# A change to a kernel

A Trainium2 kernel in raw Bass. Each change is traced through the code before it is run; then its result is given, and at the end why.

## The inputs

From the reference program:

~~~python
kernel_name = 'mk_perceiver_d1_seqx_r4_75b70d'
~~~

The reference program's inputs, by name, type and shape:

~~~text
x: float32 [2, 256, 512]
ctx_2048: float32 [2, 4096, 512]
mask_BxSx4224_bf0: bool [2, 256, 1056]
L0_xattn_wq: float32 [512, 512]
L0_xattn_wk: float32 [512, 512]
L0_xattn_wv: float32 [512, 512]
L0_xattn_wo: float32 [512, 512]
L0_attn_wq: float32 [512, 512]
L0_attn_wk: float32 [512, 512]
L0_attn_wv: float32 [512, 512]
L0_attn_wo: float32 [512, 512]
L0_attn_fq1_w: float32 [32, 32]
L0_attn_fq1_b: float32 [32]
L0_attn_fq2_w: float32 [32, 32]
L0_attn_fq2_b: float32 [32]
L0_attn_fk1_w: float32 [32, 32]
L0_attn_fk1_b: float32 [32]
L0_attn_fk2_w: float32 [32, 32]
L0_attn_fk2_b: float32 [32]
L0_attn_norm_w: float32 [32]
L0_ffn_w_gate: float32 [2048, 512]
L0_ffn_w_up: float32 [2048, 512]
L0_ffn_w_down: float32 [512, 2048]
~~~

## The kernel

This version passes the check below. Parts that the changes do not touch are left out, as marked.

~~~python
import concourse.bass as bass
from concourse import mybir
from contextlib import ExitStack
import numpy as np
B, L, D = 2, 256, 512
KV = 4096
HEADS, DK = 16, 32
FF = 2048
P = 128
QT = L // P
T4 = B * QT
DC = D // P
CH = 512
KT = CH // P
# ... lines 15 to 17 left out
LN_EPS = 1e-5
Q_EPS = 1e-5
RMS_EPS = 1e-5
XSCALE = float(D) ** -0.5
LSCALE = float(DK) ** -0.5
# ... lines 23 to 28 stand in the diff
                    w_gate, w_up, w_down, out):
    fp32 = mybir.dt.float32
    f32r = mybir.dt.float32r
    bf16 = mybir.dt.bfloat16
# ... lines 33 to 43 left out
    with es:
        def sb(name, shape, dt):
            return es.enter_context(nc.sbuf_tensor(name, shape, dt))
        def sem(name):
            return es.enter_context(nc.semaphore(name))
# ... lines 49 to 51 left out
        def raw(ap):
            return ap.bitcast(fp32)
        Q_SLOT, KN_SLOT, VN_SLOT, HT_SLOT, W0_SLOT, W1_SLOT = range(6)
        qT = slot(Q_SLOT)
        knT = slot(KN_SLOT)
        vn = slot(VN_SLOT)
        hT = slot(HT_SLOT)
        w0 = slot(W0_SLOT)
        w1 = slot(W1_SLOT)
        kT = slot(HT_SLOT)
        vbuf = [slot(KN_SLOT), slot(VN_SLOT)]
        pT = [w0[0][:, :, 0:256], w0[1][:, :, 0:256]]
        x_sb = sb("x_sb", [P, T4, D], fp32)
        stage = sb("stage", [P, 2, KT, D], fp32)
        wst = sb("wst", [P, 4, 4 * D], fp32)
        acc = sb("acc", [P, T4, D], fp32)
# ... lines 68 to 78 stand in the diff
        mv = sb("mv", [P, T4, 2], fp32)
        vare = sb("vare", [P, T4], fp32)
        rstd = sb("rstd", [P, T4], fp32)
        mhalf = sb("mhalf", [P, T4], fp32)
        nmc = sb("nmc", [P, QT], fp32)
        nmax = sb("nmax", [P, B, 2, QT], fp32)
        mbias = sb("mbias", [P, QT], fp32)
        mdiff = sb("mdiff", [P, 2, QT], fp32)
        alpha = sb("alpha", [P, 2, QT], fp32)
        rsum = sb("rsum", [P, 2, QT], fp32)
        lsum = sb("lsum", [P, B, QT], fp32)
        lres = sb("lres", [P, B, QT], fp32)
        asum = sb("asum", [P, UNITS], fp32)
        wmean = sb("wmean", [P, 3], fp32)
        wtot = sb("wtot", [P, 3], fp32)
        thr = sb("thr", [P, 2, 3], fp32)
# ... lines 95 to 100 stand in the diff
        amax = sb("amax", [P, T4], fp32)
        qsc = sb("qsc", [P, T4], fp32)
        rsc = sb("rsc", [P, T4], fp32)
        zmax = sb("zmax", [P, 4, T4], fp32)
        ps = es.enter_context(nc.psum_tensor("ps", [P, 8, 512], fp32))
        half = [ps[:, 0:4, :], ps[:, 4:8, :]]
        S = ps[:, 4:6, :]
        PV = ps[:, 6:8, :]
        TPb = ps[:, 0:2, :].rearrange("p a (k q) -> p (a k) q", q=256)
        def bank16(n):
            return ps[:, n:n + 2, :].rearrange("p a n -> p (a n)").bitcast(bf16)
        consts_loaded = sem("consts_loaded")
        x_loaded = [sem(f"x_loaded{n}") for n in range(T4)]
        small_loaded = sem("small_loaded")
        w_loaded = [sem(f"w_loaded{n}") for n in range(4)]
# ... lines 116 to 124 left out
        full = sem("full")
        hi_done = sem("hi_done")
        lo_done = sem("lo_done")
# ... lines 128 to 153 left out
        acc_done = sem("acc_done")
        lrec = sem("lrec")
        a_norm = sem("a_norm")
        x_upd = sem("x_upd")
# ... lines 158 to 169 stand in the diff
        ls_lo = sem("ls_lo")
# ... lines 171 to 176 stand in the diff
        o_norm = sem("o_norm")
        o_hi = sem("o_hi")
        o_lo = sem("o_lo")
        q_amax = sem("q_amax")
# ... lines 181 to 207 left out
        XSRC = [wst[:, n, :].rearrange("p (t d) -> p t d", t=4) for n in range(4)]
        h_sb = acc
        T, PA, PB, PX, U = "transpose", "product, transposed", "product", "product into x", "unit"
        R1 = [(T, XSRC[0], None, w0),
              (T, h_sb, None, hT),
              (T, XSRC[1], None, w1),
              (PA, w0, hT, qT),
              (T, XSRC[2], None, w0),
              (PA, w1, hT, knT),
              (PB, hT, w0, vn),
              (T, XSRC[3], None, w1)]
        R2 = [(T, XSRC[0], None, qT),
              (U, 10, None, None),
              (T, acc, None, kT),
              (T, XSRC[1], None, knT),
              (T, XSRC[2], None, w0),
              (PX, kT, w1, None),
              (U, 11, None, None),
# ... lines 226 to 240 stand in the diff
            return sum(1 if r[0] == U else 4 for r in ROUNDS[:n])
        def splits_before(n):
            return sum(4 for r in ROUNDS[:n] if r[0] in (T, PA, PB))
        def xupds_before(n):
            return sum(4 for r in ROUNDS[:n] if r[0] == PX)
        def banks_free(pe, n, m):
            if n >= 2:
                kind, unit = ROUNDS[n - 2][:2]
                if kind == U:
                    pe.wait_ge(ffn_ev, unit + 1)
                elif kind == PX:
                    pe.wait_ge(x_upd, xupds_before(n - 2) + m + 1)
                else:
                    pe.wait_ge(lo_done, splits_before(n - 2) + m + 1)
        def split(pe, n):
            pe.wait_ge(lo_done, splits_before(n + 1))
        def round_pe(pe, n, tile_ready=None):
            kind, a, b, _ = ROUNDS[n]
            dst = half[n % 2]
            if kind == U:
                banks_free(pe, n, 3)
                for blk in range(16):
                    last = nc.tensor.transpose(bank16(4 * (n % 2))[:, blk * P:(blk + 1) * P],
                                               tern[:, a % 2, blk * P:(blk + 1) * P], identb[:, :])
                last.then_inc(full, 1)
            elif kind == T and tile_ready is not None:
                done, before = tile_ready
                for t in range(T4):
                    pe.wait_ge(done, before + t + 1)
                    for c in range(DC):
                        if t == 0:
                            banks_free(pe, n, c)
                        last = nc.tensor.transpose(dst[:, c, t * P:(t + 1) * P], a[:, t, c * P:(c + 1) * P], ident)
                        if t == T4 - 1:
                            last.then_inc(full, 1)
            elif kind == T:
                for c in range(DC):
                    banks_free(pe, n, c)
                    for t in range(4):
                        last = nc.tensor.transpose(dst[:, c, t * P:(t + 1) * P], a[:, t, c * P:(c + 1) * P],
                                                   ident)
                    last.then_inc(full, 1)
            else:
                for m in range(4):
                    banks_free(pe, n, m)
                    for c in range(DC):
                        for j, (u, v) in enumerate(((0, 0), (0, 1), (1, 0))):
                            last = nc.tensor.matmul(dst[:, m, :], a[u][:, c, m * P:(m + 1) * P], b[v][:, c, :],
                                                    start=(c == 0 and j == 0), stop=(c == DC - 1 and j == 2))
                    last.then_inc(full, 1)
        def round_act(act, n):
            kind, a, _, dst = ROUNDS[n]
            if kind == PX:
                return
            if kind == U:
                act.wait_ge(full, fulls_before(n) + 1)
                nc.scalar.activation(wt8[:, a, :], bank16(4 * (n % 2)), ACT.Copy, saturate=False).then_inc(ffn_ev, 1)
                return
            for m in range(4):
                act.wait_ge(full, fulls_before(n) + m + 1)
                nc.scalar.copy(dst[0][:, m, :], half[n % 2][:, m, :]).then_inc(hi_done, 1)
        def round_dve(dve, n):
            kind, _, _, dst = ROUNDS[n]
            if kind in (U, PX):
                return
            for m in range(4):
                dve.wait_ge(hi_done, splits_before(n) + m + 1)
                nc.vector.tensor_tensor(dst[1][:, m, :], half[n % 2][:, m, :], raw(dst[0][:, m, :]), ALU.subtract)\
                    .then_inc(lo_done, 1)
# ... lines 310 to 313 left out
        def layer_norm(dve, which, n=None, done=None):
            def normalise(t):
                dve.wait_ge(ln_rs, T4 * which + t + 1)
                nc.vector.tensor_scalar(h_sb[:, t, :], x_sb[:, t, :], mv[:, t, 0:1], rstd[:, t:t + 1],
                                        ALU.subtract, ALU.mult).then_inc(h_ready, 1)
            for t in range(T4):
                if which == 0:
                    dve.wait_ge(x_loaded[t], 16)
                else:
                    dve.wait_ge(full, fulls_before(n) + t + 1)
                    nc.vector.tensor_tensor(x_sb[:, t, :], x_sb[:, t, :], half[n % 2][:, t, :], ALU.add).then_inc(x_upd, 1)
                    dve.wait_ge(x_upd, T4 * (which - 1) + t + 1)
                nc.vector.bn_stats(bn[:, t, :], x_sb[:, t, :]).then_inc(ln_bn, 1)
                dve.wait_ge(ln_bn, T4 * which + t + 1)
                nc.vector.bn_aggr(mv[:, t, :], bn[:, t, :]).then_inc(ln_mv, 1)
                dve.wait_ge(ln_mv, T4 * which + t + 1)
                nc.vector.tensor_scalar(vare[:, t:t + 1], mv[:, t, 1:2], LN_EPS, None, ALU.add).then_inc(ln_ve, 1)
                if t:
                    normalise(t - 1)
            normalise(T4 - 1)
# ... lines 334 to 349 left out
        def butterfly(eng, t, s, lo, hi, done):
            w = 8 >> s
            src, dst = ((Y0[t % 2], Y1), (Y1, Y0[t % 2]))[s % 2]
            src = src.rearrange("p (a two w n) -> p a two w n", two=2, w=w, n=P)[:, :, :, :, lo:hi]
            dst = dst.rearrange("p (a two w n) -> p a two w n", two=2, w=w, n=P)[:, :, :, :, lo:hi]
            eng.tensor_tensor(dst[:, :, 0, :, :], src[:, :, 0, :, :], src[:, :, 1, :, :], ALU.add).then_inc(done, 1)
            eng.tensor_tensor(dst[:, :, 1, :, :], src[:, :, 0, :, :], src[:, :, 1, :, :], ALU.subtract).then_inc(done, 1)
        @block.sync
        def _(sp):
            for t in range(T4):
                sp.dma_start(x_sb[:, t, :], x_v[:, t, :]).then_inc(x_loaded[t], 16)
            for n, w in enumerate((xwq, xwk, xwv, xwo)):
                sp.dma_start(XSRC[n], w.rearrange("(t p) d -> p t d", p=P)).then_inc(w_loaded[n], 16)
                if n == 0:
                    sp.dma_start(cst[:, :], consts).then_inc(consts_loaded, 16)
# ... lines 365 to 370 left out
            def load_unit(j):
                if j < 4:
                    sp.wait_ge(full, fulls_before((1, 3, 5, 8)[j]))
                else:
                    sp.wait_ge(ffn_tern, j - 3)
                sp.dma_start(wst[:, j % 4, :].rearrange("p (t h) -> p t h", h=unit_v[j].shape[2]), unit_v[j])\
                    .then_inc(w_loaded[j % 4], 16)
# ... lines 378 to 387 left out
            for n, w in enumerate((awq, awk, awv, awo)):
                sp.wait_ge(ffn_tern, 9 + n)
                sp.dma_start(XSRC[n], w.rearrange("(t p) d -> p t d", p=P)).then_inc(w_loaded[n], 16)
# ... lines 391 to 395 left out
        def _(pool):
            nc.gpsimd.memset(fwn[:, :, :], 0.0).then_inc(pool_init, 1)
# ... lines 398 to 401 left out
            for f, (w, bias) in enumerate(((fq1_w, fq1_b), (fq2_w, fq2_b), (fk1_w, fk1_b), (fk2_w, fk2_b))):
                for m in range(4):
                    pool.dma_start(fwn[32 * m:32 * m + 32, f, 32 * m:32 * m + 32], w).then_inc(small_loaded, 16)
                    pool.dma_start(fb[32 * m:32 * m + 32, f:f + 1], bias.rearrange("(p a) -> p a", a=1))\
                        .then_inc(small_loaded, 16)
            for m in range(4):
                pool.dma_start(nwc[32 * m:32 * m + 32, :], norm_w.rearrange("(p a) -> p a", a=1)).then_inc(small_loaded, 16)
            def value_low(k, par):
                pool.wait_ge(v_hi, k + 1)
                nc.gpsimd.tensor_tensor(vbuf[par][1], stage[:, par, :, :], raw(vbuf[par][0]), ALU.subtract)\
                    .then_inc(v_lo, 1)
            with pool.Fori(0, B * CPB // 2) as i:
# ... lines 414 to 419 stand in the diff
                    if s == 0:
                        pool.wait_ge(y_copied, t + 1)
                    if 4 * t + s:
                        pool.wait_ge(bfly_p, 2 * (4 * t + s))
                    butterfly(nc.gpsimd, t, s, VCOLS, P, bfly_p)
        @block.tensor
        def _(pe):
            pe.wait_ge(consts_loaded, 16)
            for n in range(N1):
                if n in (0, 2, 4, 7):
                    pe.wait_ge(w_loaded[(0, 2, 4, 7).index(n)], 16)
                if n in (3, 5, 6):
                    split(pe, {3: 1, 5: 2, 6: 4}[n])
                round_pe(pe, n, tile_ready=(h_ready, 0) if n == 1 else None)
            PASS = ((0, 0), (0, 1), (1, 0))
# ... lines 435 to 478 left out
            def totals(n):
                pe.wait_ge(pool_init, 3)
                pe.wait_ge(ffn_abs, 4 * (n + 1))
                nc.tensor.matmul(ps[:, 4, 0:UNITS], ones[:, :], asum[:, :], start=True, stop=True).then_inc(ffn_tot, 1)
# ... lines 483 to 527 left out
            step(1, 15, 1, last_chunk=True, unit=9)
            pe.wait_ge(pT_lo, NSTEP)
            pe.wait_ge(acc_done, NSTEP - 1)
            pe.wait_ge(v_lo, B * CPB)
            weigh(vbuf[1], KT, 0)
# ... lines 533 to 602 stand in the diff
                    last = nc.tensor.transpose(bank16(0)[:, c * 512 + t * P:c * 512 + (t + 1) * P],
                                               hq[:, t, c * P:(c + 1) * P], identb[:, :])
            last.then_inc(hqT_full, 1)
            pe.wait_ge(diag_ready, T4)
            for t in range(T4):
                last = nc.tensor.matmul(ps[:, 2, t * P:(t + 1) * P], ones[:, :], probs[:, 1, t * P:(t + 1) * P],
# ... lines 609 to 647 left out
        def _(act):
            for n in range(N1):
                round_act(act, n)
            def magnitudes(j, place, loaded, spare=0):
                act.wait_ge(w_loaded[place], loaded)
# ... lines 653 to 658 left out
            def value_high(k, par, load, waited):
                act.wait_ge(ctx_loaded[par], load)
                act.wait_ge(pv_done, waited)
                nc.scalar.copy(vbuf[par][0], stage[:, par, :, :]).then_inc(v_hi, 1)
            def softmax(g, par, n):
                act.wait_ge(bias_ready, g + 1)
                for q in range(QT):
                    last = nc.scalar.activation(probs[:, q, 0:n], S[:, q, 0:n], ACT.Exp, bias=mbias[:, q:q + 1],
                                                scale=XSCALE, accum_out=rsum[:, par, q:q + 1])
                last.then_inc(probs_ready, 1)
                act.wait_ge(diff_ready, g + 1)
                nc.scalar.activation(alpha[:, par, :], mdiff[:, par, :], ACT.Exp, scale=XSCALE).then_inc(alpha_ready, 1)
            def keys_high(k):
                act.wait_ge(kT_full, k + 1)
                for s in range(2):
                    nc.scalar.copy(kT[0][:, 2 * s:2 * s + 2, :], half[0][:, 2 * s:2 * s + 2, :]).then_inc(kT_hi, 1)
            def probs_high(g, kts):
                act.wait_ge(pT_full, g + 1)
                nc.scalar.copy(pT[0][:, 0:kts, :], TPb[:, 0:kts, :]).then_inc(pT_hi, 1)
# ... lines 678 to 713 left out
            step(11, 1, 96, 12, unit=6, mags=(10, 2, 64))
            step(12, 0, 112, 13, unit=7, mags=(11, 3, 64))
            step(13, 1, 112, 14)
            step(14, 0, 128, 15, unit=8)
# ... lines 718 to 758 stand in the diff
            act.wait_ge(rb_full, 1)
            nc.scalar.copy(rb, ps[:, 2, :]).then_inc(rb_done, 1)
            for i in range(FC):
                act.wait_ge(g_scaled, i + 1)
                nc.scalar.activation(stage[:, 1, i % 4, :], gsc[:, i % 4, :], ACT.Silu).then_inc(g_act, 1)
            def transform_in(t):
# ... lines 765 to 769 left out
                nc.scalar.copy(Y0[t % 2], half[0].rearrange("p a n -> p (a n)")).then_inc(y_copied, 1)
            transform_in(0)
            for t in range(T4):
# ... lines 773 to 780 left out
                nc.scalar.copy(zT, bank16(4).rearrange("p (i n) -> p i n", i=FC)).then_inc(zT_done, 1)
        @block.vector
        def _(dve):
# ... lines 784 to 786 left out
            nc.vector.tensor_copy(identb[:, :], ident).then_inc(inits, 1)
# ... lines 788 to 791 left out
            nc.vector.memset(epsc[:, :], RMS_EPS).then_inc(inits, 1)
            nc.vector.memset(rndc[:, :], ROUND).then_inc(inits, 1)
            dve.wait_ge(full, fulls_before(2))
            nc.vector.memset(acc[:, :, :], 0.0).then_inc(inits, 1)
            dve.wait_ge(inits, 7)
            def thresholds(n):
# ... lines 798 to 801 left out
                nc.vector.tensor_scalar(wmean[:, :], wtot[:, :], 1.0 / (FF * D), Q_EPS, ALU.mult, ALU.max).then_inc(ffn_mean, 1)
                dve.wait_ge(ffn_mean, n + 1)
                nc.vector.tensor_scalar(thr[:, 0, :], wmean[:, :], 0.5, None, ALU.mult).then_inc(ffn_thr, 1)
                nc.vector.tensor_scalar(thr[:, 1, :], wmean[:, :], -0.5, None, ALU.mult).then_inc(ffn_thr, 1)
# ... lines 806 to 817 left out
            def running_max(b, g, par, old, n):
# ... lines 819 to 823 left out
                nc.vector.tensor_scalar(mbias[:, :], nmax[:, b, par, :], XSCALE, None, ALU.mult).then_inc(bias_ready, 1)
# ... lines 825 to 832 left out
            def accumulate(b, g, par):
                dve.wait_ge(alpha_ready, g + 1)
                nc.vector.tensor_tensor(lsum[:, b, :], lsum[:, b, :], alpha[:, par, :], ALU.mult).then_inc(lscaled, 1)
                dve.wait_ge(lscaled, 2 * g + 1)
                nc.vector.tensor_tensor(lsum[:, b, :], lsum[:, b, :], rsum[:, par, :], ALU.add).then_inc(lscaled, 1)
# ... lines 838 to 857 left out
            def normalise(b):
                nc.vector.reciprocal(lres[:, b, :], lsum[:, b, :]).then_inc(lrec, 1)
# ... lines 860 to 878 left out
            def running_max_(b, g, par, old, n):
# ... lines 880 to 884 left out
                nc.vector.tensor_scalar(mbias[:, :], nmax[:, b, par, :], XSCALE, None, ALU.mult).then_inc(bias_ready, 1)
# ... lines 886 to 900 left out
            normalise(0)
            step(1, 14, 0, unit=(8, 2, 0, 0))
            step(1, 15, 1, more=False, unit=(9, 2, 1, 1))
            ternary(10, 2, 2, 0)
# ... lines 905 to 953 stand in the diff
            nc.vector.tensor_scalar(rsc[:, :], amax[:, :], Q_EPS, 1.0 / QB, ALU.max, ALU.mult).then_inc(q_clip, 1)
            dve.wait_ge(q_clip, 1)
            nc.vector.reciprocal(qsc[:, :], rsc[:, :]).then_inc(q_rec, 1)
            dve.wait_ge(q_rec, 1)
            for t in range(T4):
                nc.vector.tensor_scalar(h_sb[:, t, :], h_sb[:, t, :], qsc[:, t:t + 1], ROUND, ALU.mult, ALU.add).then_inc(q_rnd, 1)
            for t in range(T4):
                dve.wait_ge(q_rnd, t + 1)
                nc.vector.tensor_scalar(hq[:, t, :], h_sb[:, t, :], ROUND, QB - 1, ALU.subtract, ALU.min).then_inc(hq_ready, 1)
            for t in range(T4):
                nc.vector.tensor_scalar(probs[:, 1, t * P:(t + 1) * P], ident, rsc[:, t:t + 1], wmean[:, 0:1], ALU.mult,
                                        ALU.mult).then_inc(diag_ready, 1)
            dve.wait_ge(rb_done, 1)
            for i in range(FC + 1):
                if i < FC:
# ... lines 969 to 971 left out
                    nc.vector.tensor_tensor(gsc[:, i % 4, :], ps[:, 2 * (i % 4), :], rb, ALU.mult).then_inc(g_scaled, 1)
# ... lines 973 to 977 left out
            nc.vector.tensor_scalar(zmax[:, 3, :], rsc[:, :], wmean[:, 1:2], float(FF) ** -0.5, ALU.mult, ALU.mult).then_inc(z_t, 1)
            dve.wait_ge(z_t, 1)
            def finish(t):
                dve.wait_ge(dn_full, t + 1)
                nc.vector.scalar_tensor_tensor(out=x_sb[:, t, :], in0=ps[:, 6 + t % 2, :], scalar=zmax[:, 1, t:t + 1],
                                               in1=x_sb[:, t, :], op0=ALU.mult, op1=ALU.add).then_inc(y_out, 1)
            for t in range(T4):
# ... lines 985 to 997 left out
                nc.vector.reciprocal(zmax[:, 2, t:t + 1], zmax[:, 1, t:t + 1]).then_inc(z_amax, 1)
# ... lines 999 to 1001 left out
                nc.vector.tensor_scalar(zmax[:, 1, t:t + 1], zmax[:, 1, t:t + 1], wmean[:, 2:3], 1.0 / QB, ALU.mult, ALU.mult)\
# ... lines 1003 to 1008 left out
                nc.vector.tensor_scalar(zq, Y0[t % 2], ROUND, QB - 1, ALU.subtract, ALU.min).then_inc(z_ready, 1)
            finish(T4 - 1)
_INS = ["x", "ctx_2048", "L0_xattn_wq", "L0_xattn_wk", "L0_xattn_wv", "L0_xattn_wo",
        "L0_attn_wq", "L0_attn_wk", "L0_attn_wv", "L0_attn_wo", "L0_attn_fq1_w", "L0_attn_fq1_b", "L0_attn_fq2_w",
        "L0_attn_fq2_b", "L0_attn_fk1_w", "L0_attn_fk1_b", "L0_attn_fk2_w", "L0_attn_fk2_b", "L0_attn_norm_w",
        "L0_ffn_w_gate", "L0_ffn_w_up", "L0_ffn_w_down"]
def constants():
    n = np.arange(P)
# ... lines 1017 to 1026 stand in the diff
    nc = bacc.Bacc("TRN2", target_bir_lowering=False, num_devices=1)
    arrays, args = {}, []
    given = [(n, np.ascontiguousarray(inputs[n])) for n in _INS]
    given.insert(2, ("consts", constants()))
    for name, a in given:
        arrays[f"in_{name}"] = a
        args.append(nc.dram_tensor(f"in_{name}", a.shape, mybir.dt.from_np(a.dtype), kind="ExternalInput").ap())
    o = nc.dram_tensor("out_x", (B, L, D), mybir.dt.float32, kind="ExternalOutput").ap()
# ... lines 1035 to 1037 left out
~~~

## The check

Each version is built for the chip and then run in the instruction-level simulator with its race detector on. The run must end, and the outputs must be finite and agree with the reference within bounds. A version can fail by a data race, a semaphore race, a deadlock, NaN or inf, wrong values, a read of memory that it has not written, or a refusal by the build. The simulator fills memory that was never written with NaN and refuses most reads of bytes that still belong to an earlier tile.

## Change 1, to the kernel above

~~~diff
--- before.py
+++ after.py
@@ -23,6 +23,7 @@
 QB = 128.0
 ROUND = 12582912.0
 LOWEST = -3.0e38
+CW = 7 * P + 2 * HEADS - DC
 UNITS = 12
 def perceiver_layer(nc, x, ctx, consts, xwq, xwk, xwv, xwo, awq, awk, awv, awo,
                     fq1_w, fq1_b, fq2_w, fq2_b, fk1_w, fk1_b, fk2_w, fk2_b, norm_w,
@@ -68,11 +69,12 @@
         probs = sb("probs", [P, QT, CH], fp32)
         wt8 = sb("wt8", [P, UNITS, 4 * D], fp8)
         tern = sb("tern", [P, 2, 4 * D], bf16)
-        cst = sb("cst", [P, 6 * P], fp32)
+        cst = sb("cst", [P, CW], fp32)
         ident = cst[:, 0:P]
         hada = cst[:, P:2 * P]
-        smask = cst[:, 2 * P:5 * P]
-        heads = cst[:, 5 * P:6 * P]
+        smask = cst[:, 2 * P:3 * P]
+        spread = cst[0:HEADS, 3 * P:7 * P]
+        gather = cst[:, 7 * P:CW]
         identb = sb("identb", [P, P], bf16)
         ones = sb("ones", [P, P], fp32)
         bn = sb("bn", [P, T4, 6], fp32)
@@ -95,6 +97,7 @@
         epsc = sb("epsc", [P, 1], fp32)
         rndc = sb("rndc", [P, 1], fp32)
         fb = sb("fb", [P, 4], fp32)
+        fbs = sb("fbs", [P, 1], fp32)
         nwc = sb("nwc", [P, 1], fp32)
         fwn = sb("fwn", [P, 4, P], fp32)
         fwT = sb("fwT", [P, 2, 4, P], f32r)
@@ -158,12 +161,21 @@
         fw_full = sem("fw_full")
         fw_hi = sem("fw_hi")
         fw_lo = sem("fw_lo")
-        f1_full = sem("f1_full")
-        f2_full = sem("f2_full")
-        f1_done = sem("f1_done")
-        f_prod = sem("f_prod")
-        f_hi = sem("f_hi")
-        f_lo = sem("f_lo")
+        fq_full = sem("fq_full")
+        fk_full = sem("fk_full")
+        fq_bias = sem("fq_bias")
+        fk_bias = sem("fk_bias")
+        q_prod = sem("q_prod")
+        k_prod = sem("k_prod")
+        qm_zero = sem("qm_zero")
+        qm_hi = sem("qm_hi")
+        qm_lo = sem("qm_lo")
+        k_hi = sem("k_hi")
+        k_lo = sem("k_lo")
+        bias_scaled = sem("bias_scaled")
+        table = sem("table")
+        bc_full = sem("bc_full")
+        ls_off = sem("ls_off")
         ls_full = sem("ls_full")
         ls_mask = sem("ls_mask")
         ls_hi = sem("ls_hi")
@@ -171,6 +183,7 @@
         lo_full = sem("lo_full")
         o_copied = sem("o_copied")
         o_sq = sem("o_sq")
+        o_sq_last = sem("o_sq_last")
         ss_full = sem("ss_full")
         o_root = sem("o_root")
         o_rec = sem("o_rec")
@@ -226,15 +239,24 @@
               (T, h_sb, None, hT),
               (PB, hT, w0, vn),
               (PA, qT, hT, w0),
-              (PA, knT, hT, w1),
-              (T, XSRC[3], None, knT)]
-        R3 = [(PX, qT, knT, None)]
+              (PA, knT, hT, w1)]
+        R3 = [(T, XSRC[3], None, w0),
+              (PX, None, w0, None)]
         Q1T, K1T, V1 = w0, w1, vn
-        smT = [[p[:, :, 0:3 * P] for p in w] for w in (w0, w1)]
+        K2T = w1
+        Qm = qT
+        smT = [[p[:, 0:3, :] for p in w] for w in (knT, hT)]
+        BLOCKS = ((0, 0), (1, 1), (0, 1))
+        f1q, f1k, prodQ, prodK = (stage[:, 0, r, :].rearrange("p (a n) -> p a n", a=2) for r in range(4))
+        masked = stage[:, 1, :, :].rearrange("p (a b) n -> p a b n", a=2)
         osq = wst[:, 0, :].rearrange("p (e n) -> p e n", e=4)
-        ort = wst[:, 1, :].rearrange("p (e n) -> p e n", e=4)
-        orc = wst[:, 2, :].rearrange("p (e n) -> p e n", e=4)
-        Q2T, K2T = qT, hT
+        ort = wst[0:HEADS, 1, 0:B * L].rearrange("p (b n) -> p b n", b=B)
+        orr = wst[0:HEADS, 1, B * L:2 * B * L].rearrange("p (b n) -> p b n", b=B)
+        onorm = wst[:, 2, :].rearrange("p (e n) -> p e n", e=4)
+        def o_part(b, h, v):
+            if b == 0:
+                return (knT, hT)[h][v][:, 3, :].rearrange("p (e n) -> p e n", e=2)
+            return qT[v][:, 2 * h:2 * h + 2, 0:L]
         ROUNDS = R1 + R2 + R3
         N1, N2 = len(R1), len(R1) + len(R2)
         def fulls_before(n):
@@ -414,6 +436,35 @@
                 for s in range(2):
                     value_low(2 * i + s, s)
             inverse_root(pool, 1)
+            pool.wait_ge(full, fulls_before(N2 - 1))
+            for v in range(2):
+                nc.gpsimd.memset(raw(Qm[v]), 0.0).then_inc(qm_zero, 1)
+            pool.wait_ge(qm_zero, 2)
+            def maps_split(u):
+                b, e = u // 4, u % 4
+                cols = slice(b * L, (b + 1) * L)
+                pool.wait_ge(k_prod, u + 1)
+                nc.gpsimd.tensor_copy(K2T[0][:, e, cols], prodK[:, u % 2, :]).then_inc(k_hi, 1)
+                pool.wait_ge(k_hi, u + 1)
+                nc.gpsimd.tensor_tensor(K2T[1][:, e, cols], prodK[:, u % 2, :], raw(K2T[0][:, e, cols]), ALU.subtract)\
+                    .then_inc(k_lo, 1)
+                pool.wait_ge(qm_hi, u + 1)
+                pool.wait_ge(k_lo, u + 1)
+                for m in range(4):
+                    rows = slice(32 * m, 32 * m + 32)
+                    place = slice(u % 2 * L, (u % 2 + 1) * L)
+                    nc.gpsimd.tensor_tensor(Qm[1][rows, m, place], prodQ[rows, u % 2, :], raw(Qm[0][rows, m, place]),
+                                            ALU.subtract).then_inc(qm_lo, 1)
+                    pool.wait_ge(qm_lo, 4 * u + m + 1)
+            maps_split(0)
+            maps_split(1)
+            for u in range(7):
+                if u < 6:
+                    maps_split(u + 2)
+                b, e = u // 4, u % 4
+                pool.wait_ge(o_copied, u + 1)
+                nc.gpsimd.tensor_tensor(osq[:, e, b * L:(b + 1) * L], acc[:, e, b * L:(b + 1) * L],
+                                        acc[:, e, b * L:(b + 1) * L], ALU.mult).then_inc(o_sq, 1)
             inverse_root(pool, 2)
             for t in range(T4):
                 for s in range(4):
@@ -533,70 +584,126 @@
             pe.wait_ge(ffn_ev, 10)
             for n in range(N1, N2):
                 kind, r = ROUNDS[n][0], n - N1
-                if r in (0, 3, 4, 11):
-                    pe.wait_ge(w_loaded[(0, 3, 4, 11).index(r)], 16 * 5)
+                if r in (0, 3, 4):
+                    pe.wait_ge(w_loaded[(0, 3, 4).index(r)], 16 * 5)
                 if kind == U:
                     pe.wait_ge(ffn_tern, ROUNDS[n][1] + 1)
                 if r in (5, 8):
                     split(pe, N1 + {5: 2, 8: 7}[r])
+                if r == 8:
+                    pe.wait_ge(fw_lo, 1)
                 round_pe(pe, n, tile_ready={2: (a_norm, 0), 7: (h_ready, T4)}.get(r))
-            pe.wait_ge(small_loaded, 16 * 36)
-            split(pe, N2 - 2)
-            for f in range(4):
-                last = nc.tensor.transpose(ps[:, 0, f * P:(f + 1) * P], fwn[:, f, :], ident)
-            last.then_inc(fw_full, 1)
-            pe.wait_ge(fw_lo, 1)
-            split(pe, N2 - 1)
-            for s, src in enumerate((Q1T, K1T)):
-                if s:
-                    pe.wait_ge(f_prod, 4)
-                for e in range(4):
+                if r == 6:
+                    pe.wait_ge(small_loaded, 16 * 36)
+                    for f in range(4):
+                        last = nc.tensor.transpose(ps[:, 2, f * P:(f + 1) * P], fwn[:, f, :], ident)
+                    last.then_inc(fw_full, 1)
+            def feature_maps(u):
+                b, e = u // 4, u % 4
+                for s, (src, ready, done) in enumerate(((Q1T, q_prod, fq_full), (K1T, k_prod, fk_full))):
+                    if u:
+                        pe.wait_ge(ready, u)
+                    elif s:
+                        split(pe, N2 - 1)
+                    else:
+                        split(pe, N2 - 2)
                     for f in range(2):
-                        for j, (u, v) in enumerate(PASS):
-                            last = nc.tensor.matmul(ps[:, 4 * f + e, :], fwT[:, u, 2 * s + f, :], src[v][:, e, :],
-                                                    start=(j == 0), stop=(j == 2))
-                        last.then_inc((f1_full, f2_full)[f], 1)
-            pe.wait_ge(f_lo, 2)
-            pe.wait_ge(f_prod, 8)
+                        for j, (p, q) in enumerate(PASS):
+                            last = nc.tensor.matmul(ps[:, 6 + s, f * L:(f + 1) * L], fwT[:, p, 2 * s + f, :],
+                                                    src[q][:, e, b * L:(b + 1) * L], start=(j == 0), stop=(j == 2))
+                    last.then_inc(done, 1)
             def lin_scores(u):
-                e, b = u // 2, u % 2
-                if u >= 1:
+                b, e = u // 4, u % 4
+                pe.wait_ge(k_lo, u + 1)
+                pe.wait_ge(qm_lo, 4 * u + 4)
+                if u:
                     pe.wait_ge(ls_mask, u)
-                for m in range(4):
-                    rows = slice(32 * m, 32 * m + 32)
-                    for t in range(2):
-                        for j, (p, q) in enumerate(PASS):
-                            last = nc.tensor.matmul(ps[:, m, 256 * t:256 + 128 * t],
-                                                    K2T[p][rows, e, b * L + t * P:b * L + (t + 1) * P],
-                                                    Q2T[q][rows, e, b * L + t * P:(b + 1) * L],
-                                                    start=(j == 0), stop=(j == 2), tile_position=(32 * m, 0))
+                    pe.wait_ge(ls_lo, 2 * u - 1)
+                for n, (kt, qt) in enumerate(BLOCKS):
+                    for j, (p, q) in enumerate(PASS):
+                        last = nc.tensor.matmul(ps[:, n, :], K2T[p][:, e, b * L + kt * P:b * L + (kt + 1) * P],
+                                                Qm[q][:, :, u % 2 * L + qt * P:u % 2 * L + (qt + 1) * P],
+                                                start=(j == 0), stop=(j == 2))
                 last.then_inc(ls_full, 1)
             def lin_out(u):
-                e, b = u // 2, u % 2
-                pe.wait_ge(ls_lo, u + 1)
-                if u >= 2:
-                    pe.wait_ge(o_copied, u - 1)
+                b, e = u // 4, u % 4
+                pe.wait_ge(ls_lo, 2 * u + 2)
+                if u:
+                    pe.wait_ge(o_copied, u)
                 cols = slice(e * P, (e + 1) * P)
-                for m in range(4):
-                    dst = ps[:, 4 + 2 * (u % 2) + m // 2, (m % 2) * L:(m % 2 + 1) * L]
-                    for j, (p, q) in enumerate(PASS):
-                        nc.tensor.matmul(dst, V1[p][:, 2 * b, cols], smT[u % 2][q][:, m, 0:2 * P], start=(j == 0), stop=False)
-                    for j, (p, q) in enumerate(PASS):
-                        last = nc.tensor.matmul(dst[:, P:2 * P], V1[p][:, 2 * b + 1, cols], smT[u % 2][q][:, m, 2 * P:3 * P],
-                                                start=False, stop=(j == 2))
+                for bank, terms in ((4, ((0, 0),)), (5, ((0, 2), (1, 1)))):
+                    for i, (kt, n) in enumerate(terms):
+                        for j, (p, q) in enumerate(PASS):
+                            last = nc.tensor.matmul(ps[:, bank, :], V1[p][:, 2 * b + kt, cols], smT[u % 2][q][:, n, :],
+                                                    start=(i == 0 and j == 0), stop=(i == len(terms) - 1 and j == 2))
                 last.then_inc(lo_full, 1)
+            def sum_squares(u):
+                b, e = u // 4, u % 4
+                if u < 7:
+                    pe.wait_ge(o_sq, u + 1)
+                else:
+                    pe.wait_ge(o_sq_last, 1)
+                if u == 4:
+                    pe.wait_ge(o_norm, 2)
+                nc.tensor.matmul(ps[0:HEADS, 3, 0:L], gather[:, DC * (3 - e):DC * (3 - e) + HEADS],
+                                 osq[:, e, b * L:(b + 1) * L], start=(e == 0), stop=(e == 3)).then_inc(ss_full, 1)
+            def spread_root(b, h, bank):
+                pe.wait_ge(o_rec, b + 1)
+                for e in (2 * h, 2 * h + 1):
+                    last = nc.tensor.matmul(ps[:, bank, e % 2 * L:(e % 2 + 1) * L], spread[:, e * P:(e + 1) * P], orr[:, b, :],
+                                            start=True, stop=True)
+                last.then_inc(bc_full, 1)
+            def transpose_out_weight(h):
+                for c in (2 * h, 2 * h + 1):
+                    if h:
+                        pe.wait_ge(lo_done, splits_before(N2) + c - 1)
+                    for t in range(4):
+                        last = nc.tensor.transpose(ps[:, 6 + c % 2, t * P:(t + 1) * P], XSRC[3][:, t, c * P:(c + 1) * P], ident)
+                    last.then_inc(full, 1)
+            def out_product(m):
+                b, q0 = m // QT, m % QT * P
+                for c in range(DC):
+                    for j, (u, v) in enumerate(PASS):
+                        last = nc.tensor.matmul(ps[:, m, :], o_part(b, c // 2, u)[:, c % 2, q0:q0 + P], w0[v][:, c, :],
+                                                start=(c == 0 and j == 0), stop=(c == DC - 1 and j == 2))
+                last.then_inc(full, 1)
+            feature_maps(0)
+            feature_maps(1)
             lin_scores(0)
             for u in range(8):
+                if u < 6:
+                    feature_maps(u + 2)
+                if u == 6:
+                    pe.wait_ge(w_loaded[3], 16 * 5)
+                    pe.wait_ge(q_prod, 8)
+                    pe.wait_ge(k_prod, 8)
+                    transpose_out_weight(0)
+                if u == 7:
+                    transpose_out_weight(1)
+                    for v in (4, 5):
+                        sum_squares(v)
                 if u < 7:
                     lin_scores(u + 1)
+                if 1 <= u < 5:
+                    sum_squares(u - 1)
+                if u in (5, 6):
+                    if u == 6:
+                        pe.wait_ge(o_norm, 1)
+                    spread_root(0, u - 5, 3)
                 lin_out(u)
+            sum_squares(6)
             pe.wait_ge(ls_mask, 8)
-            for e in range(4):
-                pe.wait_ge(o_sq, e + 1)
-                nc.tensor.matmul(ps[:, e, :], heads, osq[:, e, :], start=True, stop=True).then_inc(ss_full, 1)
+            pe.wait_ge(ls_lo, 16)
+            pe.wait_ge(o_lo, 2)
+            split(pe, N2)
+            out_product(0)
+            sum_squares(7)
+            out_product(1)
+            for h in range(2):
+                spread_root(1, h, 6 + h)
             pe.wait_ge(o_lo, 4)
-            pe.wait_ge(o_copied, 8)
-            round_pe(pe, N2)
+            out_product(2)
+            out_product(3)
             pe.wait_ge(hq_ready, T4)
             for c in range(DC):
                 for t in range(T4):
@@ -718,41 +825,77 @@
             step(15, 1, 128, 16, more=False, unit=9)
             for n in range(N1, N2):
                 round_act(act, n)
-            act.wait_ge(fw_full, 1)
-            nc.scalar.copy(fwT[:, 0, :, :], ps[:, 0, :].rearrange("p (f n) -> p f n", f=4)).then_inc(fw_hi, 1)
-            for s in range(2):
-                dst = (Q2T, K2T)[s]
-                for e in range(4):
-                    act.wait_ge(f1_full, 4 * s + e + 1)
-                    if s:
-                        act.wait_ge(f_prod, e + 1)
-                    nc.scalar.activation(stage[:, 0, e, :], ps[:, e, :], ACT.Identity, bias=fb[:, 2 * s:2 * s + 1])\
-                        .then_inc(f1_done, 1)
-                act.wait_ge(f_prod, 4 * s + 4)
-                nc.scalar.copy(dst[0], stage[:, 1, :, :]).then_inc(f_hi, 1)
+                if ROUNDS[n][:2] == (U, 11):
+                    act.wait_ge(fw_full, 1)
+                    nc.scalar.copy(fwT[:, 0, :, :], ps[:, 2, :].rearrange("p (f n) -> p f n", f=4)).then_inc(fw_hi, 1)
+            def maps_bias(u):
+                for src, dst, bias, scale, given, used, done in (
+                        (6, f1q, fbs[:, 0:1], LSCALE, fq_full, q_prod, fq_bias), (7, f1k, fb[:, 2:3], 1.0, fk_full, k_prod, fk_bias)):
+                    act.wait_ge(given, u + 1)
+                    if u >= 2:
+                        act.wait_ge(used, u - 1)
+                    nc.scalar.activation(dst[:, u % 2, :], ps[:, src, 0:L], ACT.Identity, bias=bias, scale=scale)\
+                        .then_inc(done, 1)
+            def queries_high(u):
+                act.wait_ge(q_prod, u + 1)
+                if u >= 2:
+                    act.wait_ge(ls_full, u - 1)
+                for m in range(4):
+                    rows = slice(32 * m, 32 * m + 32)
+                    last = nc.scalar.copy(Qm[0][rows, m, u % 2 * L:(u % 2 + 1) * L], prodQ[rows, u % 2, :])
+                last.then_inc(qm_hi, 1)
+            def scores_high(u):
+                act.wait_ge(ls_full, u + 1)
+                if u >= 2:
+                    act.wait_ge(lo_full, u - 1)
+                nc.scalar.copy(smT[u % 2][0][:, 2, :], ps[:, 2, :]).then_inc(ls_off, 1)
+                act.wait_ge(ls_mask, u + 1)
+                nc.scalar.copy(smT[u % 2][0][:, 0:2, :], masked[:, u % 2, :, :]).then_inc(ls_hi, 1)
             def out_copy(u):
-                e, b = u // 2, u % 2
+                b, e = u // 4, u % 4
                 act.wait_ge(lo_full, u + 1)
                 for m in range(4):
                     rows = slice(32 * m, 32 * m + 32)
-                    last = nc.scalar.copy(acc[rows, e, b * L:(b + 1) * L],
-                                          ps[rows, 4 + 2 * (u % 2) + m // 2, (m % 2) * L:(m % 2 + 1) * L])
+                    last = nc.scalar.copy(acc[rows, e, b * L:(b + 1) * L].rearrange("p (a n) -> p a n", a=2),
+                                          ps[rows, 4:6, m * P:(m + 1) * P])
                 last.then_inc(o_copied, 1)
-                if b:
-                    act.wait_ge(o_copied, u + 1)
-                    nc.scalar.activation(osq[:, e, :], acc[:, e, :], ACT.Square).then_inc(o_sq, 1)
+            def root(b):
+                act.wait_ge(ss_full, 4 * b + 4)
+                nc.scalar.activation(ort[:, b, :], ps[0:HEADS, 3, 0:L], ACT.Sqrt, scale=1.0 / DK, bias=epsc[0:HEADS, 0:1])\
+                    .then_inc(o_root, 1)
+            def out_high(b, h):
+                act.wait_ge(o_norm, 2 * b + h + 1)
+                nc.scalar.copy(o_part(b, h, 0), onorm[:, 2 * h:2 * h + 2, b * L:(b + 1) * L]).then_inc(o_hi, 1)
+            nc.scalar.activation(ort[:, 1, 0:1], epsc[0:HEADS, 0:1], ACT.Sqrt).then_inc(table, 1)
+            act.wait_ge(table, 1)
+            act.wait_ge(bias_scaled, 1)
+            maps_bias(0)
+            act.wait_ge(qm_zero, 2)
+            queries_high(0)
+            maps_bias(1)
+            queries_high(1)
+            scores_high(0)
             for u in range(8):
-                act.wait_ge(ls_mask, u + 1)
-                nc.scalar.copy(smT[u % 2][0], stage[:, u % 2, :, 0:3 * P]).then_inc(ls_hi, 1)
-                if u:
-                    out_copy(u - 1)
-            out_copy(7)
-            for e in range(4):
-                act.wait_ge(ss_full, e + 1)
-                nc.scalar.activation(ort[:, e, :], ps[:, e, :], ACT.Sqrt, scale=1.0 / DK, bias=epsc[:, 0:1]).then_inc(o_root, 1)
-            for e in range(4):
-                act.wait_ge(o_norm, e + 1)
-                nc.scalar.copy(qT[0][:, e, :], orc[:, e, :]).then_inc(o_hi, 1)
+                if u < 6:
+                    maps_bias(u + 2)
+                    queries_high(u + 2)
+                if u >= 6:
+                    for c in (2 * u - 12, 2 * u - 11):
+                        act.wait_ge(full, fulls_before(N2) + c + 1)
+                        nc.scalar.copy(w0[0][:, c, :], ps[:, 6 + c % 2, :]).then_inc(hi_done, 1)
+                if u < 7:
+                    scores_high(u + 1)
+                if u == 4:
+                    root(0)
+                if u >= 6:
+                    out_high(0, u - 6)
+                out_copy(u)
+                if u == 7:
+                    act.wait_ge(o_copied, 8)
+                    nc.scalar.activation(osq[:, 3, L:2 * L], acc[:, 3, L:2 * L], ACT.Square).then_inc(o_sq_last, 1)
+            root(1)
+            for h in range(2):
+                out_high(1, h)
             act.wait_ge(hqT_full, 1)
             act.wait_ge(hq_ready, T4)
             nc.scalar.copy(hqT, bank16(0).rearrange("p (c n) -> p c n", c=DC)).then_inc(hqT_done, 1)
@@ -905,49 +1048,75 @@
             ternary(11, 2, 3, 1)
             accumulate(B - 1, NSTEP - 1, 1)
             normalise(1)
+            dve.wait_ge(small_loaded, 16 * 36)
+            nc.vector.tensor_scalar(fbs[:, :], fb[:, 0:1], LSCALE, None, ALU.mult).then_inc(bias_scaled, 1)
             for n in range(N1, N2):
                 round_dve(dve, n)
                 if ROUNDS[n][0] == PX:
                     layer_norm(dve, 1, n)
-            dve.wait_ge(fw_hi, 1)
-            nc.vector.tensor_tensor(fwT[:, 1, :, :], ps[:, 0, :].rearrange("p (f n) -> p f n", f=4), raw(fwT[:, 0, :, :]),
-                                    ALU.subtract).then_inc(fw_lo, 1)
-            for s in range(2):
-                dst = (Q2T, K2T)[s]
-                if s:
-                    dve.wait_ge(f_hi, 1)
-                for e in range(4):
-                    dve.wait_ge(f1_done, 4 * s + e + 1)
-                    dve.wait_ge(f2_full, 4 * s + e + 1)
-                    if s and e == 0:
-                        dve.wait_ge(f_lo, 1)
-                    nc.vector.scalar_tensor_tensor(out=stage[:, 1, e, :], in0=ps[:, 4 + e, :],
-                                                   scalar=fb[:, 2 * s + 1:2 * s + 2], in1=stage[:, 0, e, :],
-                                                   op0=ALU.add, op1=ALU.mult).then_inc(f_prod, 1)
-                dve.wait_ge(f_hi, s + 1)
-                nc.vector.tensor_tensor(dst[1], stage[:, 1, :, :], raw(dst[0]), ALU.subtract).then_inc(f_lo, 1)
-            dve.wait_ge(f_lo, 2)
+                    dve.wait_ge(fw_hi, 1)
+                    nc.vector.tensor_tensor(fwT[:, 1, :, :], ps[:, 2, :].rearrange("p (f n) -> p f n", f=4),
+                                            raw(fwT[:, 0, :, :]), ALU.subtract).then_inc(fw_lo, 1)
+            def maps_product(u):
+                for src, f1, bias, dst, given, used, parts, done in (
+                        (6, f1q, 1, prodQ, fq_bias, qm_lo, 4, q_prod), (7, f1k, 3, prodK, fk_bias, k_lo, 1, k_prod)):
+                    dve.wait_ge(given, u + 1)
+                    if u >= 2:
+                        dve.wait_ge(used, parts * (u - 1))
+                    nc.vector.scalar_tensor_tensor(out=dst[:, u % 2, :], in0=ps[:, src, L:2 * L], scalar=fb[:, bias:bias + 1],
+                                                   in1=f1[:, u % 2, :], op0=ALU.add, op1=ALU.mult).then_inc(done, 1)
+            def mask_scores(u):
+                dve.wait_ge(ls_full, u + 1)
+                nc.vector.tensor_tensor(masked[:, u % 2, :, :].rearrange("p a (m n) -> p (a m) n", n=P),
+                                        ps[:, 0:2, :].rearrange("p a (m n) -> p (a m) n", n=P),
+                                        smask.unsqueeze(1).to_broadcast([P, 8, P]), ALU.mult).then_inc(ls_mask, 1)
+            def scores_low(u):
+                dve.wait_ge(ls_off, u + 1)
+                nc.vector.tensor_tensor(smT[u % 2][1][:, 2, :], ps[:, 2, :], raw(smT[u % 2][0][:, 2, :]), ALU.subtract)\
+                    .then_inc(ls_lo, 1)
+                dve.wait_ge(ls_hi, u + 1)
+                nc.vector.tensor_tensor(smT[u % 2][1][:, 0:2, :], masked[:, u % 2, :, :], raw(smT[u % 2][0][:, 0:2, :]),
+                                        ALU.subtract).then_inc(ls_lo, 1)
+            def inverse(b):
+                dve.wait_ge(o_root, b + 1)
+                nc.vector.reciprocal(orr[:, b, :], ort[:, b, :]).then_inc(o_rec, 1)
+            def out_norm(b, h, bank):
+                dve.wait_ge(bc_full, 2 * b + h + 1)
+                nc.vector.scalar_tensor_tensor(out=onorm[:, 2 * h:2 * h + 2, b * L:(b + 1) * L],
+                                               in0=acc[:, 2 * h:2 * h + 2, b * L:(b + 1) * L], scalar=nwc[:, 0:1],
+                                               in1=ps[:, bank, :].rearrange("p (e n) -> p e n", e=2),
+                                               op0=ALU.mult, op1=ALU.mult).then_inc(o_norm, 1)
+            def out_low(b, h):
+                dve.wait_ge(o_hi, 2 * b + h + 1)
+                nc.vector.tensor_tensor(o_part(b, h, 1), onorm[:, 2 * h:2 * h + 2, b * L:(b + 1) * L], raw(o_part(b, h, 0)),
+                                        ALU.subtract).then_inc(o_lo, 1)
+            maps_product(0)
+            maps_product(1)
+            mask_scores(0)
+            scores_low(0)
             for u in range(8):
-                dve.wait_ge(ls_full, u + 1)
-                nc.vector.tensor_tensor(stage[:, u % 2, :, 0:3 * P], half[0][:, :, 0:3 * P],
-                                        smask.unsqueeze(1).to_broadcast([P, 4, 3 * P]), ALU.mult).then_inc(ls_mask, 1)
-                if u >= 2:
-                    dve.wait_ge(lo_full, u - 1)
-                dve.wait_ge(ls_hi, u + 1)
-                nc.vector.tensor_tensor(smT[u % 2][1], stage[:, u % 2, :, 0:3 * P], raw(smT[u % 2][0]), ALU.subtract)\
-                    .then_inc(ls_lo, 1)
-            for e in range(4):
-                dve.wait_ge(o_root, e + 1)
-                nc.vector.reciprocal(orc[:, e, :], ort[:, e, :]).then_inc(o_rec, 1)
-                dve.wait_ge(o_rec, e + 1)
-                nc.vector.scalar_tensor_tensor(out=orc[:, e, :], in0=acc[:, e, :], scalar=nwc[:, 0:1], in1=orc[:, e, :],
-                                               op0=ALU.mult, op1=ALU.mult).then_inc(o_norm, 1)
-                if e:
-                    dve.wait_ge(o_hi, e)
-                    nc.vector.tensor_tensor(qT[1][:, e - 1, :], orc[:, e - 1, :], raw(qT[0][:, e - 1, :]), ALU.subtract).then_inc(o_lo, 1)
-            dve.wait_ge(o_hi, 4)
-            nc.vector.tensor_tensor(qT[1][:, 3, :], orc[:, 3, :], raw(qT[0][:, 3, :]), ALU.subtract).then_inc(o_lo, 1)
-            layer_norm(dve, 2, N2)
+                if u < 6:
+                    maps_product(u + 2)
+                if u < 7:
+                    mask_scores(u + 1)
+                if u >= 6:
+                    for c in (2 * u - 12, 2 * u - 11):
+                        dve.wait_ge(hi_done, splits_before(N2) + c + 1)
+                        nc.vector.tensor_tensor(w0[1][:, c, :], ps[:, 6 + c % 2, :], raw(w0[0][:, c, :]), ALU.subtract)\
+                            .then_inc(lo_done, 1)
+                if u < 7:
+                    scores_low(u + 1)
+                if u == 4:
+                    inverse(0)
+                if u in (5, 6):
+                    out_norm(0, u - 5, 3)
+                if u >= 6:
+                    out_low(0, u - 6)
+            inverse(1)
+            for h in range(2):
+                out_norm(1, h, 6 + h)
+                out_low(1, h)
+            layer_norm(dve, 2, N2 + 1)
             dve.wait_ge(h_ready, 3 * T4)
             nc.vector.tensor_reduce(amax[:, :], h_sb[:, :, :], AX.X, ALU.max, apply_absolute_value=True).then_inc(q_amax, 1)
             dve.wait_ge(q_amax, 1)
@@ -1017,10 +1186,12 @@
     had = np.ones((1, 1), np.float32)
     while had.shape[0] < P:
         had = np.block([[had, had], [had, -had]])
-    causal = np.where(n[:, None] <= n[None, :], LSCALE, 0.0)
-    full = np.full((P, P), LSCALE)
-    head = (n[:, None] // DK == n[None, :] // DK).astype(np.float32)
-    return np.concatenate([np.eye(P), had, causal, full, causal, head], axis=1).astype(np.float32)
+    causal = n[:, None] <= n[None, :]
+    spread = np.zeros((P, DC * P))
+    spread[:HEADS] = np.arange(HEADS)[:, None] == (np.arange(DC)[:, None] * DC + n[None, :] // DK).reshape(1, -1)
+    gather = np.zeros((P, 2 * HEADS - DC))
+    gather[n, HEADS - DC + n // DK] = 1.0
+    return np.concatenate([np.eye(P), had, causal, spread, gather], axis=1).astype(np.float32)
 def kernel(**inputs):
     import concourse.bacc as bacc
     from concourse.bass_utils import run_bass_kernel_spmd as run
~~~

### Trace

1. Hunks in order.
- `CW = 7*P + 2*HEADS - DC` = 896+32-4 = 924. `cst` widens, with `smask`, `spread` and `gather` as its slices.
- `fbs` is new. The f-semaphores are replaced by q/k ones, plus `bias_scaled`, `table`, `bc_full`, `ls_off` and `o_sq_last`.
- R2 loses its last round, and R3 becomes a hand-issued T into w0 followed by PX. K2T = w1, Qm = qT, and smT lies in knT/hT.
- Pool gains the memset of Qm, `maps_split` and the squares.
- PE, ACT and DVE get pipelines over u=0..7 (b=u//4, e=u%4). Banks are 0-2 scores, 3 sums/spread, 4-5 output, 6-7 maps.
- `constants()` is rebuilt.

2. Constants. The widths are 128+128+128+512+28 = 924, equal to CW. `gather[n, 12+n//32]` sliced from `4*(3-e)` puts the ones in columns 4e..4e+3 (e=0: slice 12:28; e=3: slice 0:16, columns 12..15). `spread` row h is one where h = 4e+n//32. The two agree. `causal` holds key<=query and carries no scale. The scale enters once, through `scale=LSCALE` and `fbs`, on f1 of the queries.

3. Space. Six slots, read as two [P,4,512] 4-byte halves each, take 98304. x_sb, stage, wst and acc add 65536 (163840). probs 4096, wt8 24576 and tern 8192 give 200704. cst 3696, identb 256, ones 512 and bn 96 give 205264. fwn 2048 and fwT 4096 give 211408. The small tensors add 448, total 211856. With every small tensor and cst rounded up to 32 bytes the total is about 212288, against about 208 KiB. It fits, barely. The slot helper is left out, so its shape is inferred from use.

4. Round numbering. R1 has 8 rounds and R2 now has 11, so N2=19. Round 17 (PA into w0) uses banks 4-7, and round 18 (PA into w1) uses 0-3. The hand-issued T is index 19 and PX is index 20. `layer_norm(dve, 2, N2 + 1)` reads half[0], banks 0-3, which is where `out_product(m)` writes. Its wait is `fulls_before(20)+t+1`, and the T contributes four `full` increments through `transpose_out_weight`. The counts match.

5. Does the transpose into bank 2 after r=6 hit live data? Round 14 is U and waits `banks_free(pe, n, 3)`, all four splits of round 12, so bank 2 is empty. The unit itself occupies banks 0-1. Round 16 next writes bank 2 behind `pe.wait_ge(fw_lo, 1)`. DVE waits `fw_hi` inside the r=5 branch, while ACT produces it after r=6, which PE reaches without DVE's r=7 work. No cycle arises.

6. Qm. Pool waits `fulls_before(N2 - 1)`, rounds 0..17. Round 17 is the last reader of qT, so the memset is safe. ACT waits `qm_zero` 2 before `queries_high(0)`. For u=2, `ls_full` 1 shows that scores 0 has read the same half. Pool's low part waits `qm_hi` u+1 and inherits that. Off-head rows are never written before the final o_part, so they stay zero. The memset of a raw view of a float32r tensor is an operand form on which the Trainium skill does not say anything adverse.

7. K2T and K1T are both w1. Does writing K2T destroy K1T before use? `maps_split(u)` writes columns (b,e) of u after `k_prod` u+1. That follows `feature_maps(u)`, the only reader of that block. Later units read other blocks, so the in-place overwrite holds. Likewise w0 (Q1T) is overwritten at u=6 only after PE waited `q_prod` 8.

8. Stage reuse. `maps_product(2)` rewrites prodQ[0] after `qm_lo` 4, four parts of unit 0, and prodK after `k_lo` 1. f1q is rewritten after `q_prod` u-1. masked[u%2] is rewritten after `ls_full` u+1; PE had waited `ls_lo` 2u-1, beyond both lows of u-2, the second of which followed `ls_hi`.

9. PSUM conflicts. In banks 6/7, DVE waits `fq_bias`/`fk_bias` after ACT's read, and PE waits `q_prod`/`k_prod` u before the next write. In bank 2 the ACT copy raises `ls_off`, DVE's low follows, and PE waits `2 * u - 1`. Banks 0-1 are read by DVE while ACT is in bank 2, so they are different banks. In banks 4-5, `o_copied` u precedes `lin_out(u)`. Two start flags in bank 6 open one after the other, each group closed first, so clearing the bits harms nothing.

10. Bank 3. sum_squares 0..3 accumulate at trips u=1..4, root(0) reads, and `o_rec` 1 gates spread at trip 5. The second spread waits `o_norm` 1, and sum_squares(4) waits `o_norm` 2. Groups 4..7 then accumulate, with no bank 3 write between them: out_product(0) is bank 0 and the later spreads are banks 6 and 7. out_product(3) comes after `o_lo` 4.

11. Deadlock, first trips. PE: maps 0, 1, scores 0. At u=0, maps 2 needs `q_prod` 2, given. Scores 1 needs `qm_lo` 8 and `ls_lo` 1, both from work that precedes any wait on scores 1. ACT's `queries_high(2)` needs `ls_full` 1. Pool splits unit 2 before waiting `o_copied` 1. `out_copy(0)` follows scores_high(1), which PE feeds before `lin_out(0)`.

12. Middle trip u=4. PE: maps 6, scores 5, squares 3 (`o_sq` 4, from Pool after out_copy(3) of trip 3). ACT: scores_high(5), root(0). DVE: inverse(0). Trip 5: spread, then DVE's out_norm after scores_low(6), fed by scores 6, which PE issues before spread. It closes.

13. Last trips. PE u=6: transposes c=0,1, scores 7, `o_norm` 1, spread, out 6. DVE u=6: mask 7, lows c=0,1, scores_low 7, out_norm(0,1), all fed. PE u=7: c=2 waits one new `lo_done`, c=3 two, both from DVE trip 6. ss(5) waits `o_sq` 6, from out_copy(5). After the loop, ss(6) waits `o_sq` 7 and ss(7) waits `o_sq_last`, which ACT raises before root(1). No cycle.

14. Arithmetic. Blocks (0,0), (1,1) and (0,1) fill banks 0, 1 and 2. Output bank 4 uses block 0, while bank 5 uses V tile 0 with n=2 and V tile 1 with n=1. `out_copy` takes rows of head m from columns m*P of both banks, giving 256 queries. o_part(0) lies in index 3 of knT/hT, outside smT's 0:3. o_part(1) takes qT columns 0:L, overwritten after `ls_full` 8. Shapes [P,2,256] match.

15. Operand rules. Each DVE instruction has at most one PSUM input, and Pool touches only SBUF. Partition starts are 0/32/64/96. `ort` in wst slot 1 is free after r=3, and awo in slot 3 is untouched. The early Sqrt write to ort[:,1,0:1] is ordered by `table`.

16. Weighing. No fault was found. The riskiest new access is the in-place K2T write over K1T, closed by `pool.wait_ge(k_prod, u + 1)`. Residual doubts are the semaphore total, the tight space and the raw memset. The forecast is that the version passes.

Verdict before the run: it passes the check (chance of passing: 84 in 100).

### Result

The version passed the check.

## Why change 1 passed

A near version failed with a semaphore race:

~~~text
SemaphoreRace: Activation (I-3630) increments semaphore 177:o_sq from 7 to 8 and is not ordered after PE (I-2602)'s wait for it >= 7, which can be met by Pool (I-350) (incremented it to 7) and also by this update: on hardware the wait may pass after either.
~~~

From that version to this one:

~~~diff
--- before.py
+++ after.py
@@ -184,4 +184,5 @@
         o_copied = sem("o_copied")
         o_sq = sem("o_sq")
+        o_sq_last = sem("o_sq_last")
         ss_full = sem("ss_full")
         o_root = sem("o_root")
@@ -639,5 +640,8 @@
             def sum_squares(u):
                 b, e = u // 4, u % 4
-                pe.wait_ge(o_sq, u + 1)
+                if u < 7:
+                    pe.wait_ge(o_sq, u + 1)
+                else:
+                    pe.wait_ge(o_sq_last, 1)
                 if u == 4:
                     pe.wait_ge(o_norm, 2)
@@ -889,5 +893,5 @@
                 if u == 7:
                     act.wait_ge(o_copied, 8)
-                    nc.scalar.activation(osq[:, 3, L:2 * L], acc[:, 3, L:2 * L], ACT.Square).then_inc(o_sq, 1)
+                    nc.scalar.activation(osq[:, 3, L:2 * L], acc[:, 3, L:2 * L], ACT.Square).then_inc(o_sq_last, 1)
             root(1)
             for h in range(2):
~~~

The weak place is the squares handed to PE near the end. Pool squares units 0 to 6 (`for u in range(7)`, seven increments of `o_sq`), while ACT squares unit 7.

In the near version ACT's `ACT.Square` also incremented `o_sq`. The message gives that increment as 7 to 8, not ordered after PE's wait for `>= 7`. ACT's square waits only for `o_copied` 8, which does not depend on Pool having finished unit 6 or on PE having passed that wait. Six Pool increments plus ACT's would also make 7, so `sum_squares(6)` could read `osq` of unit 6 before Pool wrote it. That interleaving is inferred and not run; the message reports 7 from Pool and then 8 from ACT.

Here ACT's square of unit 7 carries `.then_inc(o_sq_last, 1)`, and `sum_squares(7)` takes the branch `pe.wait_ge(o_sq_last, 1)`. Units 0 to 6 keep `pe.wait_ge(o_sq, u + 1)`, so the highest wait on `o_sq` is 7 and only Pool increments it. The deciding rule is that an increment from another engine, ordered neither after a wait nor after the increments that the wait counted, must not be able to meet that wait. The passing run shows that this version satisfies the checker.

The trace in hindsight. The forecast was right. Steps 11 to 13, tracing the first, middle and last trips, carried the forecast. Step 13 names the deciding pair, `o_sq` 7 and `o_sq_last`, but uses it only to exclude a cycle; it never asks which engines increment `o_sq`, so the semaphore-race risk was passed without a stated reason. Step 16 ranks the K2T overwrite as riskiest instead. Step 3 rests on the left-out slot helper, and step 6 leaves the raw memset unsupported. The pass settles the space, the memset form and the checker's view of the semaphores for this build; no chip run is shown.

To carry over. When a change moves one unit of a counted series to another engine, list every engine that increments the semaphore and check whether the moved increment can meet an earlier unit's wait. A separate semaphore for the moved unit closed that here.
